# A change to a kernel

A Trainium2 kernel in Tile for eight cores. Each change is traced through the code before it is run; then its result is given, and at the end why.

## The inputs

From the reference program:

~~~python
kernel_name = 'mk_vit_tower_d1_tok_img512_r4_bfeb8d'
~~~

The reference program's inputs, by name, type and shape, before any split over the cores:

~~~text
x: bfloat16 [64, 1, 128, 128]
L0_tok_W1_w: bfloat16 [128, 256]
L0_tok_W1_b: bfloat16 [128]
L0_tok_W1_sw: bfloat16 [128, 256]
L0_tok_W1_sb: bfloat16 [128]
L0_tok_W2_w: bfloat16 [128, 256]
L0_tok_W2_b: bfloat16 [128]
L0_tok_W2_sw: bfloat16 [128, 256]
L0_tok_W2_sb: bfloat16 [128]
L0_tok_W3_w: bfloat16 [128, 128]
L0_tok_W3_b: bfloat16 [128]
L0_tok_eps_in1: bfloat16 [256]
L0_tok_eps_out1: bfloat16 [128]
L0_tok_eps_in2: bfloat16 [256]
L0_tok_eps_out2: bfloat16 [128]
L0_attn_W_qkv: bfloat16 [128, 256]
L0_attn_W_proj: bfloat16 [128, 128]
L0_attn_b_proj: bfloat16 [128]
L0_ffn_expert_sel: bfloat16 [32, 128]
L0_ffn_keys: bfloat16 [32, 128, 128]
L0_ffn_values: bfloat16 [32, 128, 128]
~~~

## The kernel

This version passes the check below.

~~~python
import math
import numpy as np
import concourse.bass as bass
from concourse import mybir
BF = mybir.dt.bfloat16
F32 = mybir.dt.float32
AF = mybir.ActivationFunctionType
ALU = mybir.AluOpType
AX = mybir.AxisListType
TABLES = ("center", "mean", "pos_n", "pe_c", "ind_b", "swap", "live", "blk", "pos_p0", "pos_p1", "pe")
def input_shard_spec():
    return {"x": (("core_a", "core_b", "hbm"), None, None, None)}
def _constants():
    import ml_dtypes
    L, EMB = 64, 128
    pos = np.arange(L, dtype=np.float32)[:, None]
    div = np.exp(np.arange(0, EMB, 2, dtype=np.float32) * np.float32(-math.log(10000.0) / EMB))
    ang = (pos * div).astype(np.float32)
    pe = np.stack([np.sin(ang), np.cos(ang)], axis=-1).reshape(L, EMB).astype(np.float32)
    def halves(a):
        hi = a.astype(ml_dtypes.bfloat16).astype(np.float32)
        return np.concatenate([hi, a - hi], axis=0)
    k = np.arange(128)
    row, col = k[:, None], k[None, :]
    same = (row // 32) == (col // 32)
    t = {}
    t["center"] = np.eye(128) - 1.0 / 128
    t["mean"] = np.full((128, 128), 1.0 / 128)
    t["pos_n"] = (row % 64) == (col % 64)
    t["pos_p0"], t["pos_p1"] = ((row % 64) == ((2 * col + i) % 64) for i in range(2))
    t["pe"] = halves(pe)
    t["pe_c"] = halves(pe - pe.mean(axis=1, keepdims=True))
    live = same & (row % 32 < 16)
    t["live"] = live
    t["ind_b"] = (live & (col % 32 == 17)) | ((row == col) & (row % 32 == 16))
    t["swap"] = 2.0 * ((row == col) & (row % 32 < 16)) - 1.0 * (same & (row % 32 == 17) & (col % 32 == 16)) \
        - 1.0 * (same & (row % 32 == 16) & (col % 32 == 17))
    t["blk"] = (row // 64) == (col % 32 // 16)
    bf = np.concatenate([np.asarray(t[n], np.float32) for n in TABLES], axis=1)
    f32c = np.concatenate([(row % 32 == 16), np.broadcast_to(128.0 * np.arange(1, 33), (128, 32)),
                           128.0 * (row % 32 + 1)], axis=1).astype(np.float32)
    return f32c, bf.astype(ml_dtypes.bfloat16)
def kernel(tc, ins, outs):
    nc = tc.nc
    ins = {k: v[tuple(slice(None) for _ in v.shape)] for k, v in ins.items()}
    out = outs[0][tuple(slice(None) for _ in outs[0].shape)]
    f32c, bfc = _constants()
    f32_d = nc.inline_tensor(f32c, name="cf32")
    bf_d = nc.inline_tensor(bfc, name="cbf")
    NE, NS = 32, 12
    PSUM = bass.MemoryType.PSUM
    NoSync = mybir.DependencyInfo(mybir.DependencyClass.NoSync, mybir.DependencyReason.DATA)
    def after(later, earlier):
        tc.add_manual_dep(later.ins, earlier.ins.name, NoSync, reason="order")
    pe_last = []
    def mmul(**kw):
        pe_last[:] = [nc.tensor.matmul(**kw)]
        return pe_last[0]
    def transpose(**kw):
        pe_last[:] = [nc.tensor.transpose(**kw)]
        return pe_last[0]
    def warm(n, bank, rhs=None, cols=512):
        for _ in range(n):
            mm = nc.tensor.matmul(out=bank[:, 0:cols], lhsT=ones[:, 0:128], rhs=ones[:, 0:cols] if rhs is None else rhs, start=True, stop=True)
            if pe_last:
                after(mm, pe_last[0])
            pe_last[:] = [mm]
    with (
        tc.tile_pool(name="const", bufs=1) as cp,
        tc.tile_pool(name="act", bufs=1) as ap,
        tc.tile_pool(name="work", bufs=2) as wp,
    ):
        last = {}
        def load(eng, o, i):
            ins_ = eng.dma_start(out=o, in_=i)
            if id(eng) in last:
                after(ins_, last[id(eng)])
            last[id(eng)] = ins_
            return ins_
        SP, ACT, POOL = nc.sync, nc.scalar, nc.gpsimd
        cb = cp.tile([128, len(TABLES) * 128], BF, name="cb")
        T = {n: cb[:, i * 128:(i + 1) * 128] for i, n in enumerate(TABLES)}
        idt = cp.tile([128, 128], BF, name="idt")
        ident = idt[:]
        ones = cp.tile([128, 512], BF, name="ones")
        nc.vector.memset(ones[:], 1.0)
        nc.gpsimd.memset(ident, 0.0)
        xs = ap.tile([128, 8, 8, 16], BF, name="xs")
        eps = cp.tile([128, 6], BF, name="eps")
        bias = cp.tile([128, 6], BF, name="bias")
        brow = cp.tile([128, 128], BF, name="brow")
        wsb = cp.tile([128, 4, 256], BF, name="wsb")
        w3 = cp.tile([128, 128], BF, name="w3")
        wpn = cp.tile([128, 128], BF, name="wpn")
        wqkv = cp.tile([128, 256], BF, name="wqkv")
        sel = cp.tile([32, 128], BF, name="sel")
        cf = cp.tile([128, 34], F32, name="cf")
        keys = cp.tile([128, NE, 128], BF, name="keys")
        vals = cp.tile([128, NE, 128], BF, name="vals")
        load(SP, xs[:].rearrange("p a b c -> p (a b c)"), ins["x"].flatten().rearrange("(p f) -> p f", p=128))
        for i in range(2):
            load(SP, eps[:, 4 + i:5 + i], ins[f"L0_tok_eps_out{i + 1}"].unsqueeze(1))
            load(POOL, eps[:, 2 * i:2 * i + 2], ins[f"L0_tok_eps_in{i + 1}"].rearrange("(h p) -> p h", h=2))
        ident_ = nc.gpsimd.affine_select(out=ident, in_=ident, compare_op=ALU.not_equal, fill=1.0, base=0, pattern=[[-1, 128]],
                                         channel_multiplier=1)
        after(ident_, last[id(POOL)])
        last[id(POOL)] = ident_
        for j, n in enumerate(("L0_tok_W1_sw", "L0_tok_W2_sw", "L0_tok_W1_w", "L0_tok_W2_w")):
            load(SP, wsb[:, j, :], ins[n])
        for i, n in ((0, "L0_tok_W1_b"), (2, "L0_tok_W1_sb"), (4, "L0_tok_W3_b"), (5, "L0_attn_b_proj")):
            load(POOL, bias[:, i:i + 1], ins[n].unsqueeze(1))
        nc.gpsimd.memset(brow[:], 0.0)
        perm = cp.tile([128, 4, 2, 16], BF, name="perm")
        for g in range(2):
            nc.gpsimd.tensor_copy(out=perm[:, :, g, :], in_=ident[:, g * 64:(g + 1) * 64].rearrange("p (r d) -> p r d", r=4))
        load(SP, w3[:], ins["L0_tok_W3_w"])
        for i, n in ((1, "L0_tok_W2_b"), (3, "L0_tok_W2_sb")):
            load(SP, bias[:, i:i + 1], ins[n].unsqueeze(1))
        load(SP, cb[:, 0:512], bf_d[:, 0:512])
        load(SP, wqkv[:], ins["L0_attn_W_qkv"])
        load(SP, cf[:], f32_d[:, :])
        load(SP, wpn[:], ins["L0_attn_W_proj"])
        load(SP, sel[:], ins["L0_ffn_expert_sel"])
        load(SP, cb[:, 512:], bf_d[:, 512:])
        for i, n in enumerate(("L0_tok_W3_b", "L0_attn_b_proj")):
            load(POOL, brow[i:i + 1, :], ins[n].unsqueeze(0))
        for i in range(4):
            e = slice(8 * i, 8 * i + 8)
            load(SP, keys[:, e], ins["L0_ffn_keys"][e].rearrange("e d h -> d e h"))
        for i in range(4):
            e = slice(8 * i, 8 * i + 8)
            load(SP, vals[:, e], ins["L0_ffn_values"][e].rearrange("e h d -> h e d"))
        kf, vf = keys[:].rearrange("p e h -> p (e h)"), vals[:].rearrange("p e h -> p (e h)")
        col_b, code_row, code_col = cf[:, 0:1], cf[0:1, 1:33], cf[:, 33:34]
        nc.scalar.preload_act_table_set("sqrt_and_others")
        epsc = cp.tile([128, 2], F32, name="epsc")
        nc.vector.memset(epsc[:, 0:1], 1e-5)
        nc.vector.memset(epsc[:, 1:2], 1e-18)
        zT = ap.tile([128, 512], BF, name="zT")
        w3T = cp.tile([128, 128], BF, name="w3T")
        w3c = cp.tile([128, 128], BF, name="w3c")
        bc = cp.tile([128, 2], F32, name="bc")
        with tc.tile_pool(name="ps1", bufs=1, space=PSUM) as pp:
            psw = pp.tile([128, 2, 2, 128], BF, name="psw")
            pw = [pp.tile([128, 2, 128], BF, name=f"pw{i}") for i in range(2)]
            pgi = [[pp.tile([128, 256], F32, name="pgi00")], []]
            pts = [pp.tile([128, 4, 64, 2], BF, name=f"pxt{half}") for half in range(2)]
            pgi[0].append(pp.tile([128, 256], F32, name="pgi01"))
            bank = pp.tile([128, 512], F32, name="bank")
            warm(5, bank)
            ab = wp.tile([128, 6], F32, name="ab")
            sg = wp.tile([128, 6], F32, name="sg")
            fn = cp.tile([128, 6], F32, name="fn")
            xj = ap.tile([128, 8, 8, 16], BF, name="xj")
            xjs = [nc.vector.tensor_copy(out=xj[:, half * 4:half * 4 + 4],
                                         in_=xs[:, :, half * 4:half * 4 + 4, :].rearrange("p y j x -> p j y x")) for half in range(2)]
            def noise(c, prev=None):
                op_ = nc.vector.scalar_tensor_tensor(out=ab[:, c], in0=eps[:, c], scalar=-1.0, in1=eps[:, c], op0=ALU.mult, op1=ALU.max)
                if prev:
                    after(op_, prev)
                sg_ = nc.vector.tensor_scalar(out=sg[:, c], in0=eps[:, c], scalar1=0.0, scalar2=2.0, op0=ALU.is_ge, op1=ALU.mult)
                after(sg_, op_)
                root = nc.scalar.activation(out=ab[:, c], in_=ab[:, c], func=AF.Sqrt)
                f_ = nc.vector.scalar_tensor_tensor(out=fn[:, c], in0=sg[:, c], scalar=-1.0, in1=ab[:, c], op0=ALU.add, op1=ALU.mult)
                return root, sg_, f_
            _, sg_, _ = noise(slice(4, 6), xjs[0])
            after(xjs[1], sg_)
            swo = cp.tile([128, 2, 256], BF, name="swo")
            for i in range(2):
                prev = nc.vector.tensor_scalar(out=swo[:, i], in0=wsb[:, i], scalar1=fn[:, 4 + i:5 + i], scalar2=None, op0=ALU.mult)
            cps = []
            xT = ap.tile([128, 2, 64, 8], BF, name="xT")
            for half in range(2):
                pt = pts[half]
                for jj in range(4):
                    mmul(out=pt[:, jj].rearrange("p a b -> p (a b)"), lhsT=xj[:, half * 4 + jj].rearrange("p y x -> p (y x)"),
                         rhs=ident, is_transpose=True, start=True, stop=True)
                cps.append(nc.scalar.copy(
                    out=xT[:, :, :, half * 4:half * 4 + 4].rearrange("p h b j -> p j b h"), in_=pt[:]))
            for i in range(2):
                root, sg_, fin = noise(slice(2 * i, 2 * i + 2), prev)
                after(root, cps[i])
            tblm = nc.scalar.preload_act_table_set("mish")
            after(tblm, root)
            wT = cp.tile([128, 2, 2, 128], BF, name="wT")
            wn = cp.tile([128, 2, 2, 128], BF, name="wn")
            for i in range(2):
                for ph in range(2):
                    transpose(out=psw[:, i, ph, :], in_=swo[:, i, ph * 128:(ph + 1) * 128], identity=ident)
            for i in range(2):
                for ph in range(2):
                    transpose(out=pw[i][:, ph, :], in_=wsb[:, 2 + i, ph * 128:(ph + 1) * 128], identity=ident)
            warm(2, bank)
            bn = cp.tile([128, 2], F32, name="bn")
            prev = sg_
            for i in range(2):
                cp_ = nc.vector.tensor_copy(out=wT[:, i], in_=pw[i][:])
                after(cp_, prev)
                for ph in range(2):
                    wn_ = nc.vector.scalar_tensor_tensor(out=wn[:, i, ph], in0=psw[:, i, ph], scalar=fn[:, 2 * i + ph:2 * i + ph + 1],
                                                   in1=wT[:, i, ph], op0=ALU.mult, op1=ALU.add)
                prev = nc.vector.scalar_tensor_tensor(out=bn[:, i:i + 1], in0=bias[:, 2 + i:3 + i], scalar=fn[:, 4 + i:5 + i],
                                                      in1=bias[:, i:i + 1], op0=ALU.mult, op1=ALU.add)
                after(prev, wn_)
            mish = None
            pgi[1] = [pp.tile([128, 256], F32, name=f"pgi1{i}", tag=f"pxt{i}") for i in range(2)]
            p3 = pp.tile([128, 264], F32, name="p3", tag="pw1")
            for hf in range(2):
                cols = slice(hf * 256, hf * 256 + 256)
                for i in range(2):
                    for ph in range(2):
                        mmul(out=pgi[hf][i][:], lhsT=wn[:, i, ph, :], rhs=xT[:, ph, hf * 32:(hf + 1) * 32].rearrange("p b j -> p (b j)"),
                             start=(ph == 0), stop=(ph == 1))
                m = wp.tile([128, 256], F32, name="m")
                mish = nc.scalar.activation(out=m[:], in_=pgi[hf][0][:], func=AF.Mish, bias=bn[:, 0:1])
                z_ = nc.vector.scalar_tensor_tensor(out=zT[:, cols], in0=pgi[hf][1][:], scalar=bn[:, 1:2], in1=m[:], op0=ALU.add, op1=ALU.mult)
                if hf == 0:
                    mmul(out=p3[:, 128:256], lhsT=w3[:], rhs=T["center"], start=True, stop=True)
                    mmul(out=p3[:, 0:128], lhsT=w3[:], rhs=ident, start=True, stop=True)
                    mmul(out=p3[:, 256:258], lhsT=T["center"], rhs=bias[:, 4:6], start=True, stop=True)
                    after(nc.vector.tensor_copy(out=w3c[:], in_=p3[:, 128:256]), prev)
            nc.vector.tensor_copy(out=bc[:], in_=p3[:, 256:258])
            nc.vector.tensor_tensor(out=bc[:, 1:2], in0=bc[:, 0:1], in1=bc[:, 1:2], op=ALU.add)
            after(nc.vector.tensor_copy(out=w3T[:], in_=p3[:, 0:128]), z_)
            warm(3, bank)
        wq = cp.tile([128, 2, 4, 32], BF, name="wq")
        nc.gpsimd.memset(wq[:], 0.0)
        w4 = wqkv[:].rearrange("p (d c g r) -> p d c g r", d=16, c=2, g=2)
        for g in range(2):
            nc.gpsimd.tensor_copy(out=wq[:, g, :, 0:16].rearrange("p r d -> p d r"), in_=w4[:, :, 0, g, :])
        wv = cp.tile([128, 2, 4, 16], BF, name="wv")
        for g in range(2):
            nc.gpsimd.tensor_copy(out=wv[:, g].rearrange("p r d -> p d r"), in_=w4[:, :, 1, g, :])
        vbd = ap.tile([128, 8, 4, 2, 16], BF, name="vbd")
        nc.gpsimd.memset(vbd[:], 0.0)
        w = ap.tile([128, 4, NE], BF, name="w")
        tbl1 = nc.scalar.preload_act_table_set("natural_log_exp_and_others")
        after(tbl1, mish)
        yT = ap.tile([128, 512], BF, name="yT")
        xnT = ap.tile([128, 512], BF, name="xnT")
        atT = ap.tile([128, 512], BF, name="atT")
        wTm = ap.tile([128, 512], BF, name="wTm")
        pick = ap.tile([128, 2, NE], BF, name="pick")
        code = ap.tile([1, 2, 2, NE], BF, name="code")
        top = ap.tile([1, 2, NE], BF, name="top")
        ids = ap.tile([1, 2, NE], mybir.dt.int32, name="ids")
        count = ap.tile([1, 2], F32, name="count")
        every = [ap.tile([128, 8, 258 - 2 * i], BF, name=f"every{i}") for i in range(2)]
        mine = [ap.tile([128, 258 - 2 * i], BF, name=f"mine{i}") for i in range(2)]
        nc.gpsimd.memset(mine[0][:, 256:258], 0.0)
        wprT = cp.tile([128, 128], BF, name="wprT")
        wp2 = cp.tile([128, 2, 128], BF, name="wp2")
        wpc, wpr = wp2[:, 0], wp2[:, 1]
        selT = cp.tile([128, 32], BF, name="selT")
        ov = out.rearrange("b s d -> (b s) d").rearrange("(r h p t) d -> h p r (t d)", r=8, h=2, t=2)
        def layernorm(hc, bcol_, dst, tag):
            s = wp.tile([128, 256], BF, name=f"s{tag}")
            nc.scalar.activation(out=s[:], in_=hc[:, 0:256], func=AF.Square, bias=bcol_)
            mmul(out=hc[:, 256:512], lhsT=T["mean"], rhs=s[:], start=True, stop=True)
            rs = wp.tile([128, 256], F32, name=f"rs{tag}")
            ln = nc.scalar.activation(out=rs[:], in_=hc[:, 256:512], func=AF.Ln, bias=epsc[:, 0:1])
            after(ln, tbl1)
            nc.scalar.activation(out=rs[:], in_=rs[:], func=AF.Exp, scale=-0.5)
            nc.vector.scalar_tensor_tensor(out=dst, in0=hc[:, 0:256], scalar=bcol_, in1=rs[:], op0=ALU.add, op1=ALU.mult)
            return hc[:, 256:512]
        def prepare():
            p4 = qp.tile([128, 160], F32, name="p4", tag="q")
            mmul(out=p4[:, 0:128], lhsT=wpn[:], rhs=perm[:].rearrange("p r g d -> p (r g d)"), start=True, stop=True)
            mmul(out=p4[:, 128:160], lhsT=sel[:], rhs=ident[0:32, 0:32], start=True, stop=True)
            nc.vector.tensor_copy(out=wprT[:], in_=p4[:, 0:128])
            nc.vector.tensor_copy(out=selT[:], in_=p4[:, 128:160])
            p5 = qp.tile([128, 2, 128], F32, name="p5", tag="q")
            mmul(out=p5[:, 0], lhsT=wprT[:], rhs=T["center"], start=True, stop=True)
            mmul(out=p5[:, 1], lhsT=wprT[:], rhs=ident, start=True, stop=True)
            nc.vector.tensor_copy(out=wp2[:], in_=p5[:])
        first, late, sent, spare = [], [], [], []
        order = {}
        def half(hf):
            cols = slice(hf * 256, hf * 256 + 256)
            pos2 = T["pos_n"].unsqueeze(1).to_broadcast([128, 2, 128])
            p1 = qp.tile([128, 512], F32, name="p1", tag="q")
            mmul(out=p1[:, 0:256], lhsT=T["pe_c"], rhs=pos2, start=True, stop=False)
            mmul(out=p1[:, 0:256], lhsT=w3c[:], rhs=zT[:, cols], start=False, stop=True)
            yield
            xh = xnT[:, cols]
            var = layernorm(p1, bc[:, 0:1], xh, "a")
            yield
            vm = wp.tile([128, 4], F32, name="vm")
            nc.vector.tensor_reduce(out=vm[:], in_=var.rearrange("p (b t) -> p b t", b=4), axis=AX.X, op=ALU.max)
            bm2 = wp.tile([128, 4], F32, name="bm2")
            nc.vector.tensor_scalar(out=bm2[:], in0=vm[:], scalar1=1e-5, scalar2=None, op0=ALU.add)
            nc.vector.reciprocal(out=bm2[:], in_=bm2[:])
            nc.vector.scalar_tensor_tensor(out=bm2[:], in0=vm[:], scalar=128.0, in1=bm2[:], op0=ALU.mult, op1=ALU.mult)
            pq = qp.tile([128, 2, 256], F32, name="pq", tag="q")
            for g in range(2):
                mmul(out=pq[:, g], lhsT=wq[:, g].rearrange("p r d -> p (r d)"), rhs=xh, start=(g == 0), stop=False,
                                 skip_group_check=True)
            sq = wp.tile([128, 2, 256], BF, name="sq")
            nc.scalar.activation(out=sq[:], in_=pq[:], func=AF.Square, bias=col_b)
            yield
            pv = qp.tile([128, 512], F32, name="pv", tag="q")
            s8 = sq[:].rearrange("p g (b u t) -> p (g b) u t", b=4, u=8)
            for u in range(8):
                mmul(out=pv[:, 256:320].rearrange("p (a t) -> p a t", a=8), lhsT=T["live"], rhs=s8[:, :, u, :],
                                 start=(u == 0), stop=(u == 7))
            for g in range(2):
                mmul(out=pq[:, g], lhsT=T["ind_b"], rhs=sq[:, g], start=False, stop=True, skip_group_check=True)
            red = wp.tile([128, 8], F32, name="red")
            nc.vector.tensor_reduce(out=red[:], in_=pv[:, 256:320].rearrange("p (a t) -> p a t", a=8), axis=AX.X, op=ALU.add)
            B = wp.tile([128, 2, 256], BF, name="B")
            b_ = nc.scalar.copy(out=B[:], in_=pq[:])
            if hf == 1:
                order["B"] = b_
            yield
            c = wp.tile([128, 2, 4], F32, name="c")
            nc.vector.tensor_tensor(out=c[:], in0=red[:].rearrange("p (g b) -> p g b", g=2),
                                    in1=bm2[:].unsqueeze(1).to_broadcast([128, 2, 4]), op=ALU.mult)
            nc.scalar.activation(out=c[:], in_=c[:], func=AF.Ln, bias=epsc[:, 1:2])
            c_ = nc.scalar.activation(out=c[:], in_=c[:], func=AF.Exp, scale=0.5)
            if hf == 0:
                after(order["B"], c_)
            pA = qp.tile([128, 512], F32, name="pA", tag="q")
            mmul(out=pA[:], lhsT=T["swap"], rhs=B[:].rearrange("p g t -> p (g t)"), start=True, stop=True)
            yield
            for b in range(4):
                for g in range(2):
                    mmul(out=pv[g * 64:(g + 1) * 64, b * 64:(b + 1) * 64],
                                     lhsT=xnT[:, (4 * hf + b) * 64:(4 * hf + b + 1) * 64],
                                     rhs=wv[:, g].rearrange("p r d -> p (r d)"), start=True, stop=True)
            pvv = pv[:, 0:256].rearrange("p (b r d) -> p b r d", b=4, r=4)
            nc.vector.tensor_scalar(out=c[:], in0=c[:], scalar1=1e-10, scalar2=0.01, op0=ALU.add, op1=ALU.mult)
            nc.vector.reciprocal(out=c[:], in_=c[:])
            A = wp.tile([128, 2, 256], BF, name="A")
            A_ = nc.vector.tensor_tensor(out=A[:].rearrange("p g (b t) -> p (g b) t", b=4), in0=pA[:].rearrange("p (a t) -> p a t", t=64),
                                    in1=c[:].rearrange("p g b -> p (g b)").unsqueeze(2).to_broadcast([128, 8, 64]), op=ALU.mult)
            order["A"] = A_
            yield
            for g in range(2):
                h = slice(64 * g, 64 * g + 64)
                after(nc.vector.tensor_copy(out=vbd[h, 4 * hf:4 * hf + 4, :, g, :], in_=pvv[h]), order["A"])
            eS = wp.tile([128, 4, 4, 64], BF, name="eS")
            pn = qp.tile([128, 2, 256], F32, name="pn", tag="q")
            spare[:] = [pn[:].rearrange("p a t -> p (a t)")]
            for rr in range(2):
                S = S2[hf][:, :, 0:256]
                for r2 in range(2):
                    r = 2 * rr + r2
                    for b in range(4):
                        for g in range(2):
                            mmul(out=S[g * 64:(g + 1) * 64, r2, b * 64:(b + 1) * 64], lhsT=A[r * 32:(r + 1) * 32, g, b * 64:(b + 1) * 64],
                                             rhs=B[r * 32:(r + 1) * 32, g, b * 64:(b + 1) * 64], start=True, stop=True,
                                             tile_position=(r * 32, g * 64))
                nc.scalar.activation(out=eS[:, 2 * rr:2 * rr + 2].rearrange("p r b t -> p r (b t)"), in_=S, func=AF.Exp)
                yield
                for r in range(2 * rr, 2 * rr + 2):
                    mmul(out=pn[r * 32:(r + 1) * 32, 1], lhsT=T["blk"][:, 0:32], rhs=eS[:, r].rearrange("p b t -> p (b t)"),
                                     start=True, stop=True, tile_position=(0, r * 32))
            for r in range(4):
                for b in range(4):
                    mmul(out=pn[r * 32:(r + 1) * 32, 0, b * 64:(b + 1) * 64], lhsT=vbd[:, 4 * hf + b, r].rearrange("p g d -> p (g d)"),
                                     rhs=eS[:, r, b, :], start=True, stop=True, tile_position=(0, r * 32))
            rd = wp.tile([128, 256], F32, name="rd")
            nc.scalar.activation(out=rd[:], in_=pn[:, 1], func=AF.Ln)
            nc.scalar.activation(out=rd[:], in_=rd[:], func=AF.Exp, scale=-1.0)
            yield
            nc.vector.tensor_tensor(out=atT[:, cols], in0=pn[:, 0], in1=rd[:], op=ALU.mult)
            yield
            p2 = qp.tile([128, 512], F32, name="p2", tag="q")
            mmul(out=p2[:, 0:256], lhsT=T["pe_c"], rhs=pos2, start=True, stop=False)
            mmul(out=p2[:, 0:256], lhsT=w3c[:], rhs=zT[:, cols], start=False, stop=False)
            mmul(out=p2[:, 0:256], lhsT=wpc, rhs=atT[:, cols], start=False, stop=True)
            yield
            yh = yT[:, cols]
            layernorm(p2, bc[:, 1:2], yh, "b")
            yield
            for t in range(2):
                tk = bass.ds(hf * 256 + t, 128, step=2)
                acc = pout[:, 2 * hf + t, :]
                for i, (l, r) in enumerate(((T[f"pos_p{t}"], T["pe"]), (ones[:, 0:128], brow[:]), (zT[:, tk], w3T[:]), (atT[:, tk], wpr))):
                    prev = pe_last[0]
                    mm = mmul(out=acc, lhsT=l, rhs=r, start=not first, stop=False, skip_group_check=True)
                    after(mm, prev)
                    if first:
                        after(mm, first[0])
                    else:
                        first.append(mm)
            yield
            pl, pm = (qp.tile([128, 2, 32], F32, name=n, tag="q") for n in ("pl", "pm"))
            for t in range(2):
                for o in (pl, pm):
                    mmul(out=o[:, t, :], lhsT=yT[:, (2 * hf + t) * 128:(2 * hf + t + 1) * 128], rhs=selT[:], start=True, stop=True)
            m8 = wp.tile([128, 2, 8], F32, name="m8")
            ge = wp.tile([128, 2, 32], BF, name="ge")
            for t in range(2):
                x_ = nc.vector.max(out=m8[:, t, :], in_=pl[:, t, :])
                if hf == 1:
                    after(x_, order["ge"])
            ge_ = nc.vector.tensor_tensor(out=ge[:], in0=pl[:], in1=m8[:, :, 1:2].to_broadcast([128, 2, 32]), op=ALU.is_ge)
            if hf == 0:
                order["ge"] = ge_
            else:
                after(ge_, order["ids"])
            ex = wp.tile([128, 2, 32], F32, name="ex")
            nc.scalar.activation(out=ex[:], in_=pm[:], func=AF.Exp, scale=-1.0)
            nc.vector.tensor_scalar(out=ex[:], in0=ex[:], scalar1=1e18, scalar2=1.0, op0=ALU.min, op1=ALU.add)
            nc.scalar.activation(out=ex[:], in_=ex[:], func=AF.Ln)
            nc.scalar.activation(out=ex[:], in_=ex[:], func=AF.Exp, scale=-1.0)
            yield
            pk = qp.tile([128, 512], F32, name="pk", tag="q")
            for t in range(2):
                mmul(out=pk[0:1, 0:NE], lhsT=ones[:, 0:1], rhs=ge[:, t], start=(t == 0), stop=(t == 1))
            nc.vector.scalar_tensor_tensor(out=code[:, hf, 0], in0=pk[0:1, 0:NE], scalar=0.0, in1=code_row, op0=ALU.is_gt, op1=ALU.mult)
            yield
            def weigh(prev):
                w_ = nc.vector.tensor_tensor(out=w[:, 2 * hf:2 * hf + 2], in0=ge[:], in1=ex[:], op=ALU.mult)
                after(w_, prev)
                if hf == 0:
                    order["ids"] = prev
                    order["w"] = w_
            ranked(hf, 0, weigh)
            yield
            pwt = qp.tile([128, 256], F32, name="pwt", tag="q")
            for t in range(2):
                for r in range(4):
                    mmul(out=pwt[r * 32:(r + 1) * 32, t * 128:(t + 1) * 128], lhsT=w[:, 2 * hf + t], rhs=ident, start=True, stop=True,
                         tile_position=(0, r * 32))
            nc.scalar.copy(out=wTm[:, cols], in_=pwt[:])
            picked(hf, 0)
            yield
            some = wp.tile([1, NE], F32, name="some")
            nc.vector.tensor_scalar(out=some[:], in0=code[:, hf, 0], scalar1=1.0, scalar2=None, op0=ALU.min)
            nc.vector.tensor_reduce(out=count[:, hf:hf + 1], in_=some[:], axis=AX.X, op=ALU.add)
            if hf == 1:
                nc.vector.tensor_tensor(out=mine[0][0:1, 256:257], in0=count[:, 0:1], in1=count[:, 1:2], op=ALU.max)
            yield
        def ranked(hf, k, meanwhile=None):
            for i in (2 * k, 2 * k + 1):
                src, dst = (code[:, hf, j % 2] for j in (i, i + 1))
                if i == 2:
                    nc.vector.match_replace(out=src, in_to_replace=top[:, hf, 8:16], in_values=dst, imm_value=0.0)
                m = top[:, hf, 8 * i:8 * i + 8]
                nc.vector.max(out=m, in_=src)
                i_ = nc.vector.tensor_scalar(out=ids[:, hf, 8 * i:8 * i + 8], in0=m, scalar1=-128.0, scalar2=0.0, op0=ALU.add, op1=ALU.max)
                if i == 0 and meanwhile:
                    meanwhile(i_)
                if i % 2 == 0:
                    nc.vector.match_replace(out=dst, in_to_replace=m, in_values=src, imm_value=0.0)
        def picked(hf, k):
            r = slice(16 * k, 16 * k + 16)
            pb = qp.tile([128, 16], F32, name="pb", tag="q")
            mmul(out=pb[:], lhsT=ones[0:1, 0:128], rhs=top[:, hf, r], start=True, stop=True)
            nc.vector.tensor_scalar(out=pick[:, hf, r], in0=pb[:], scalar1=code_col, scalar2=None, op0=ALU.is_equal)
        def experts(hf, lo, hi, late):
            cols = slice(hf * 256, hf * 256 + 256)
            for e in range(lo, hi, 4):
                _, regs = nc.values_load_multi_w_load_instructions(
                    ids[0:1, hf, e:e + 4], engines=[mybir.EngineType.PE], min_val=0, max_val=128 * (NE - 1),
                    skip_runtime_bounds_check_because="each is 128 times the number of an expert in use, or 0")
                rls = []
                for p in range(2):
                    ph_ = qp.tile([128, 2, 256], F32, name="ph_", tag="q")
                    for i in range(2):
                        mmul(out=ph_[:, i], lhsT=kf[:, bass.ds(regs[2 * p + i], 128)], rhs=yT[:, cols], start=True, stop=True)
                    rl = wp.tile([128, 2, 256], BF, name="rl", bufs=4)
                    nc.scalar.activation(out=rl[:], in_=ph_[:], func=AF.Relu)
                    rls.append(rl)
                if e % 8 == 0:
                    pwb = [S2[0][:, p].rearrange("p (i t) -> p i t", i=2) for p in range(2)]
                else:
                    pwb = [qp.tile([128, 2, 256], F32, name="pwb", tag="q")[:] for p in range(2)]
                for i in range(2):
                    for p in range(2):
                        r = slice(32 * p, 32 * p + 32)
                        mm = mmul(out=pwb[p][:, i], lhsT=pick[r, hf, e + 2 * p + i:e + 2 * p + i + 1].to_broadcast([32, 128]),
                                  rhs=wTm[r, cols], start=True, stop=True, tile_position=(r.start, 0))
                for p in range(2):
                    hw = wp.tile([128, 2, 256], BF, name="hw", bufs=6)
                    nc.vector.tensor_tensor(out=hw[:], in0=pwb[p], in1=rls[p][:], op=ALU.mult)
                    late.append((hf, regs[2 * p:2 * p + 2], hw))
                while len(late) > 2:
                    values(late.pop(0), mm)
                    yield
                if e == lo:
                    yield
        def values(job, mm=None):
            hf, ofs, hw = job
            for i in range(2):
                for t in range(2):
                    m = mmul(out=pout[:, 2 * hf + t, :], lhsT=hw[:, i, bass.ds(t, 128, step=2)], rhs=vf[:, bass.ds(ofs[i], 128)],
                             start=False, stop=True, skip_group_check=True)
                    if mm is not None:
                        after(m, mm)
        with tc.tile_pool(name="ps2", bufs=4, space=PSUM, reuse_waits="tile") as qp, \
                tc.tile_pool(name="ps2s", bufs=1, space=PSUM, reuse_waits="tile") as sp:
            S2 = [sp.tile([128, 2, 512], F32, name=f"S{i}") for i in range(2)]
            pout = S2[1][:, 0].rearrange("p (t d) -> p t d", t=4)
            bank = S2[1][:, 1]
            gens = [half(0), half(1)]
            WARM = [2, 3, 1, 1, 2, 1, 2, 1, 1, 2, 2, 0, 1]
            def copy_out(i):
                nc.scalar.copy(out=mine[i][:, 0:256], in_=pout[:, 2 * i:2 * i + 2, :].rearrange("p t d -> p (t d)"))
            def send(cc, i):
                cc.remote_dma_broadcast_einops(every[i][:], mine[i][:], remote_sem=cc.sems[i], repeat="R p f -> S p R f")
                cc.wait_inc(cc.sems[i], 16, acquire=[every[i][:]])
                nc.sync.dma_start(out=ov[i], in_=every[i][:, :, 0:256])
            shared = [every[0][:], every[1][:]]
            with tc.collective(replica_groups=[list(range(8))], shared_outs=shared, sems=2) as cc:
                for n, k in enumerate(WARM):
                    if n == 1:
                        prepare()
                    for g in gens:
                        next(g)
                    if n in (6, 7):
                        warm(k, spare[0], cols=256)
                    else:
                        warm(k, bank)
                next(gens[0])
                warm(2, bank, cols=256)
                warm(1, bank, kf[:, bass.ds(0, 256, step=16)], cols=256)
                next(gens[0])
                warm(1, bank, vf[:, bass.ds(0, 256, step=16)], cols=256)
                next(gens[0])
                warm(1, bank, cols=256)
                next(gens[1])
                next(gens[0])
                warm(1, bank, cols=256)
                next(gens[1])
                between = [1, 1, 0, 1]
                for i in range(2):
                    for _ in experts(i, 0, NS, late):
                        if between:
                            next(gens[between.pop(0)], None)
                        if late[0][0] == 1 and i == 1 and not sent:
                            sent.append(1)
                            copy_out(0)
                            send(cc, 0)
                for job in late:
                    values(job)
                copy_out(1)
                send(cc, 1)
            most = ap.tile([1, 1], mybir.dt.int32, name="most")
            nc.vector.tensor_reduce(out=most[:], in_=every[0][0:1, :, 256:257].rearrange("p r o -> p o r"), axis=AX.X, op=ALU.max)
            over = nc.values_load(most[0:1, 0:1], min_val=0, max_val=NE, skip_runtime_bounds_check_because="a count of at most 32 experts")
            with tc.If(over > NS, preferred_fallthrough_block=False):
                more = []
                for i in range(2):
                    ranked(i, 1)
                    picked(i, 1)
                    for _ in experts(i, NS, NE, more):
                        pass
                for job in more:
                    values(job)
                with tc.collective(replica_groups=[list(range(8))], shared_outs=shared, sems=2) as cc:
                    for i in range(2):
                        copy_out(i)
                        send(cc, i)
~~~

## The check

Each version is built for the chip and then run in the instruction-level simulator with its race detector on. The run must end, and the outputs must be finite and agree with the reference within bounds. A version can fail by a data race, a semaphore race, a deadlock, NaN or inf, wrong values, a read of memory that it has not written, or a refusal by the build. The simulator fills memory that was never written with NaN and refuses most reads of bytes that still belong to an earlier tile. Tile gives a tile its slot at its first write; tiles of one tag take their slots in the order in which the code first writes them, while other ready work may be reordered; a deadlock over slots is found when the kernel is built.

## Change 1, to the kernel above

~~~diff
--- before.py
+++ after.py
@@ -47,7 +47,7 @@
     f32c, bfc = _constants()
     f32_d = nc.inline_tensor(f32c, name="cf32")
     bf_d = nc.inline_tensor(bfc, name="cbf")
-    NE, NS = 32, 12
+    NE, NS = 32, 4
     PSUM = bass.MemoryType.PSUM
     NoSync = mybir.DependencyInfo(mybir.DependencyClass.NoSync, mybir.DependencyReason.DATA)
     def after(later, earlier):
~~~

### Trace

1. One hunk. `NE, NS = 32, 12` becomes `NE, NS = 32, 4`. `NS` appears in `experts(i, 0, NS, late)`, in `tc.If(over > NS, ...)` and in `experts(i, NS, NE, more)`. It therefore affects the trip and yield counts of the main expert loop, the order of the `half` generators interleaved with it, the `late` queue, and the fallback. No shape or tag changes.

2. Position of the generators before the expert loop. The yields of `half` in order are: after the p1 matmuls (1), layernorm a (2), `sq` (3), `B` (4), `pA` (5), `A` (6), two inside the `rr` loop (7, 8), `rd` (9), `atT` (10), p2 (11), layernorm b (12), `pout` (13), `ex` (14), `code` (15), `ranked` (16), `picked` (17), count (18). `WARM` has 13 entries, so both generators reach 13. After that `gens[0]` is advanced four times, to 17, and `gens[1]` twice, to 15. Half 0 therefore has `ids`, `wTm` and `pick`. Half 1 still lacks segment 16 (`weigh`, `ranked`), segment 17 (`wTm[:, cols]`, `picked(hf, 0)`) and segment 18.

3. Old count, for reference. With `NS` 12 and half 0: e=0 appends two jobs and yields once at `if e == lo`; e=4 gives two yields through `while len(late) > 2`; e=8 gives two more. That is five yields, so all of `between = [1, 1, 0, 1]` is consumed during half 0. `gens[1]` reaches 18 before `experts(1, ...)` starts.

4. New count, half 0. `range(0, 4, 4)` has the single trip e=0. `late` holds 2, so the while loop does not run. `if e == lo: yield` yields once, `between.pop(0)` is 1, and `next(gens[1])` runs segment 16: `ranked(1, 0, weigh)` writes `ids[:, 1, 0:16]`, `top` and `w[:, 2:4]`. The generator then ends. `between` still holds [1, 0, 1].

5. New count, half 1, e=0. Are its inputs written? `ids[0:1, 1, 0:4]` was written in segment 16, so the register loads are sound. `kf` and `yT[:, 256:512]` are written too. Next come the `pwb` matmuls: `lhsT=pick[r, hf, e + 2 * p + i:...]` with `rhs=wTm[r, cols]`, hf=1. These read `pick[0:64, 1, 0:4]` and `wTm[0:64, 256:512]`. The only writers are `nc.scalar.copy(out=wTm[:, cols], in_=pwt[:])` and `picked(hf, 0)` of half 1, both in segment 17, which has not been emitted. The fallback's `picked(i, 1)` writes columns 16 to 31 only, and later still.

6. Could Tile move the write forward? Dependencies follow the traced order, so a write traced after a read is a WAR and waits for that read. The writer of segment 17 is traced at the first yield of half 1, after these four matmuls. Both tiles already have slots through their half-0 writes, so the build has no first-write objection here. The pool `act` has `bufs=1` and nothing earlier is shown in those slots under another tag, so the bytes are ones never written.

7. Effect: the matmuls take unwritten bytes as both operands. The read is unconditional and happens on every schedule, because the order is fixed by the trace.

8. Remaining places: the send of `mine[0]`. In half 1 the first yield runs segment 17 and `late[0]` is still a half-0 job. The second yield advances `gens[0]` to 18; now `late[0][0] == 1`, so `copy_out(0)` and `send(cc, 0)` are emitted. The line `out=mine[0][0:1, 256:257]` belongs to `gens[1]` segment 18, traced only at the third yield. The broadcast thus carries the 0 from the memset, `most` becomes 0, and `over > NS` is false on every core. The fallback would be skipped even with more than four experts in use: a second fault, of values, downstream of the first.

9. Fallback bounds: `range(4, 32, 4)` has seven trips, and `ids` columns 4 to 15 come from `ranked(., 0)`, 16 to 31 from `ranked(., 1)`. Register bounds are unchanged, so no out-of-range access arises there.

10. PSUM slots: the main loop takes fewer `q` tiles. `pwb` at e=0 is `S2[0]`, in an existing bank, and half 1's pn, S and exp work on it was traced earlier. No growth in space is involved.

11. Weighing: the read of `pick` and `wTm` for half 1 before any write is certain and precedes the stale count in the send. The forecast is a failure by reading memory never written.

Verdict before the run: it reads memory that it has not written, or goes out of bounds (chance of passing: 3 in 100).

### Result

The version read memory that it had not written, or went out of bounds.

~~~text
concourse.bass_interp.WorkerFailure: Worker process crashed during simulation: 1 (exit code 1), 2 (exit code 1), 3 (exit code 1), 4 (exit code 1), 5 (exit code 1), 6 (exit code 1), 7 (exit code 1), 8 (exit code 1)
Worker 1 raised RuntimeError: Attempt to read data for sbuf tensor pick_280 (id: 46) accessed memory that's uninitialized
(The other workers' errors are in this exception's `raised`, and on stderr.)
~~~

## Trying a fix

Step 5 found this: `pick_280` in worker 1's message is `pick`, read for half 1 ahead of segment 17. The leftover `between` entries [1, 0, 1] must run before `experts(1, ...)`; draining them there also supplies the count that step 8 found missing from the send.

~~~diff
--- before.py
+++ after.py
@@ -528,4 +528,6 @@
                 between = [1, 1, 0, 1]
                 for i in range(2):
+                    while i == 1 and between:
+                        next(gens[between.pop(0)], None)
                     for _ in experts(i, 0, NS, late):
                         if between:
~~~

The drain traces segment 17 of half 1, then both segments 18, in the order of the passing kernel, so `pick`, `wTm` and the count precede their readers. `pwt` and `pb` are evacuated before the next `ph_` needs their slots. The main new risk is that `over > 4` now probably takes the fallback: seven trips per half and a second exchange over the same buffers, which twelve experts may never have exercised. That path appears sound as written. Chance of passing: 77 in 100.

The patched version passed the check.

The run confirms the whole check, with the count now traced before `send(cc, 0)`; whether the fallback ran is not shown, and no chip ran it. The patch cures the fault and keeps `NS` 4; as in the kernel before the change, no generator segment is interleaved with half 1's experts. "must run before `experts(1, ...)`" holds for the first leftover entry, segment 17; the two segments 18 need only precede `send(cc, 0)`, where they could be drained instead.

## Why change 1 failed

Tile takes dependencies from the traced order, so a writer traced after a reader waits for it and cannot supply it. Before the change, half 0's five yields emptied `between = [1, 1, 0, 1]` before half 1's experts; nothing else placed segment 17 there. A chip would be harmed too: the matmuls would use leftover bytes as selection and weights (not run).

The trace in hindsight. Step 5 decided it, resting on the counts in steps 2 to 4, which recount correctly. Step 10 is wrong in its description of `S2[0]`: `S = S2[hf][:, :, 0:256]` puts half 0's scores there and half 1's in `S2[1]`, `pn` is a tile of tag `q`, and a `[128, 2, 512]` F32 tile fills two banks, not one. Its conclusion, that PSUM use does not grow, stands, and the verdict does not rest on it. The failing run settles that the read of `pick` is met first; `wTm` is read by the same matmuls but is not named. Step 8's second fault, `send(cc, 0)` emitted before the count is written to `mine[0]`, follows from the code but was not reached. The patched version does not have it, because segment 18 of `gens[1]` is emitted before half 1's experts and so before the send.

To carry over. When a constant changes how often a generator yields, and another list of work is popped at those yields, recount which segments are emitted before each reader of their tiles.
